# A change to a kernel

A Trainium2 kernel in Tile for eight cores. Each change is traced through the code before it is run; then its result is given, and at the end why.

## The inputs

From the reference program:

~~~python
kernel_name = 'mk_audio_tower_d1_tok_audfeat512_r4_81dd2d'
~~~

The reference program's inputs, by name, type and shape, before any split over the cores:

~~~text
x: bfloat16 [32, 125, 24]
L0_tok_W: bfloat16 [128, 120]
L0_tok_b: bfloat16 [128]
L0_tok_gamma: bfloat16 [128]
L0_tok_beta: bfloat16 [128]
L0_attn_Wq: bfloat16 [128, 128]
L0_attn_bq: bfloat16 [128]
L0_attn_Wk: bfloat16 [128, 128]
L0_attn_bk: bfloat16 [128]
L0_attn_Wv: bfloat16 [128, 128]
L0_attn_bv: bfloat16 [128]
L0_attn_Wo: bfloat16 [128, 128]
L0_attn_bo: bfloat16 [128]
L0_ffn_gate_w: bfloat16 [16, 128]
L0_ffn_re_w1: bfloat16 [16, 128, 512]
L0_ffn_re_b1: bfloat16 [16, 512]
L0_ffn_re_w2: bfloat16 [16, 512, 128]
L0_ffn_re_b2: bfloat16 [16, 128]
L0_ffn_se_w1: bfloat16 [2, 128, 512]
L0_ffn_se_b1: bfloat16 [2, 512]
L0_ffn_se_w2: bfloat16 [2, 512, 128]
L0_ffn_se_b2: bfloat16 [2, 128]
~~~

## The kernel

This version passes the check below.

~~~python
import contextlib
import ml_dtypes
import numpy as np
import concourse.bass as bass
import concourse.tile as tile
from concourse import mybir
from concourse.masks import make_identity
BF = mybir.dt.bfloat16
F32 = mybir.dt.float32
ACTF = mybir.ActivationFunctionType
OP = mybir.AluOpType
AX = mybir.AxisListType
T, NB, NT, H, F, E, SH = 121, 4, 484, 128, 512, 16, 2
PN = 2 * T
NE = E + SH
ALL8 = [list(range(8))]
def input_shard_spec():
    return {"x": (("core_a", "core_b", "hbm"), None, None)}
def _consts():
    p = np.arange(128)
    ident = np.eye(128, dtype=np.float32)
    cols = np.zeros((128, 8), np.float32)
    cols[:, 0] = (p // 16) % 2 == 0
    cols[:, 1] = (p // 16) % 2 == 1
    cols[:, 2] = -(p % 32 == 16).astype(np.float32)
    cols[:, 3] = -(p % 32 == 0).astype(np.float32)
    cols[:, 4] = p == 127
    cols[:, 5] = -0.5 * (p != 127)
    a = np.concatenate([cols, 2 * ident], 1).astype(ml_dtypes.bfloat16)
    blk = (p[:, None] // 16 == p[None, :] // 16).astype(np.float32)
    cen = ident - 1.0 / 128
    cen0 = cen.copy()
    cen0[:, 127] = 0.0
    mean = np.full((128, 128), 1.0 / 128, np.float32)
    b = np.concatenate([blk, cen, cen0, mean], 1).astype(ml_dtypes.bfloat16)
    return a, b
def kernel(tc, ins, outs):
    nc = tc.nc
    V, S, G, PE = nc.vector, nc.scalar, nc.gpsimd, nc.tensor
    out = outs[0]
    ca_np, cb_np = _consts()
    ca_d = nc.inline_tensor(ca_np, name="ca_tab")
    cb_d = nc.inline_tensor(cb_np, name="cb_tab")
    ET = mybir.EngineType
    with contextlib.ExitStack() as st:
        st.enter_context(tc.manual_schedule(engines={ET.PE, ET.Activation, ET.DVE, ET.SP, ET.Pool}))
        cp = st.enter_context(tc.sbuf_pool(name="const", bufs=1))
        wp = st.enter_context(tc.sbuf_pool(name="weights", bufs=1))
        idt = cp.tile([128, 128], BF, name="idt")
        make_identity(nc, idt[:])
        idb = idt[:]
        fr = cp.tile([T, NB, 120], BF, name="fr")
        def ldx(i):
            nc.sync.dma_start(out=fr[:, 2 * i : 2 * i + 2, :], in_=bass.AP(ins["x"][:, :, :].tensor, 6000 * i, [[24, T], [3000, 2], [1, 120]]))
        ldx(0)
        wc = cp.tile([128, 120], BF, name="wc")
        nc.scalar.dma_start(out=wc[:], in_=ins["L0_tok_W"][:, :])
        ldx(1)
        ca = cp.tile([128, 136], BF, name="ca")
        idb2 = ca[:, 8:136]
        vecs = cp.tile([128, 8], BF, name="vecs")
        def ldvec(eng, i, k):
            eng.dma_start(out=vecs[:, i : i + 1], in_=ins[k][:].rearrange("(p o) -> p o", o=1))
        ldvec(nc.scalar, 0, "L0_tok_b")
        S.preload_act_table_set("natural_log_exp_and_others")
        for i, k in enumerate(("L0_tok_gamma", "L0_tok_beta", "L0_attn_bq", "L0_attn_bk", "L0_attn_bv", "L0_attn_bo")):
            ldvec(G, i + 1, k)
        cb = cp.tile([128, 512], BF, name="cb")
        nc.sync.dma_start(out=cb[:], in_=cb_d[:, :])
        blk, cen, cen0, onem = (cb[:, 128 * i : 128 * i + 128] for i in range(4))
        wa = cp.tile([128, 4, 128], BF, name="wa")
        for i, k in enumerate("qkvo"):
            nc.sync.dma_start(out=wa[:, i, :], in_=ins["L0_attn_W" + k][:, :])
        nc.sync.dma_start(out=ca[:], in_=ca_d[:, :])
        gw = cp.tile([16, 128], BF, name="gw")
        nc.sync.dma_start(out=gw[:], in_=ins["L0_ffn_gate_w"][:, :])
        w1 = wp.tile([128, NE, F], BF, name="w1")
        w1b = wp.tile([127, NE, F], BF, name="w1b")
        w1p = wp.tile([128, NE, F], BF, name="w1p")
        w2 = wp.tile([128, NE, 4, H], BF, name="w2")
        groups = [("se", 0, 2, 0), ("re", 0, 4, 2), ("re", 4, 8, 6), ("re", 8, 12, 10), ("re", 12, 16, 14)]
        b2 = cp.tile([128, 128], BF, name="b2")
        V.memset(b2[:], 0.0)
        def load_group(pre, lo, hi, s):
            n = hi - lo
            s1 = ins[f"L0_ffn_{pre}_w1"][lo:hi]
            nc.sync.dma_start(out=w1[:, s : s + n, :], in_=s1.rearrange("e p f -> p e f"))
            nc.sync.dma_start(
                out=w1b[:, s : s + n, :],
                in_=bass.AP(s1.tensor, lo * H * F + 127 * F, [[0, 127], [H * F, n], [1, F]]),
            )
            nc.sync.dma_start(out=w1p[127:128, s : s + n, :], in_=ins[f"L0_ffn_{pre}_b1"][lo:hi, :].rearrange("(o e) f -> o e f", o=1))
            nc.sync.dma_start(
                out=w2[:, s : s + n, :, :],
                in_=ins[f"L0_ffn_{pre}_w2"][lo:hi].rearrange("e (p c) h -> p e c h", c=4),
            )
        eps = cp.tile([128, 2], F32, name="eps")
        V.memset(eps[:, 0:1], 1e-5)
        V.memset(eps[:, 1:2], 1e-6)
        nhalf = cp.tile([128, 1], F32, name="nhalf")
        V.memset(nhalf[:], -0.5)
        eps5, eps6 = eps[:, 0:1], eps[:, 1:2]
        PT = cp.tile([128, NB, 8, 128], BF, name="PT")
        V.memset(PT[:, :, :, T:128], 0.0)
        NM = cp.tile([T, NB, 256], BF, name="NM")
        V.memset(NM[:], 0.0)
        vaug = cp.tile([T, NB, 8, 17], BF, name="vaug")
        V.memset(vaug[:], 1.0)
        gbuf = [cp.tile([128, 4, 256], BF, name=f"gb{i}") for i in range(3)]
        for g in gbuf:
            V.memset(g[:, :, PN:256], 0.0)
        p2 = st.enter_context(tc.psum_pool(name="psL2", bufs=2))
        pa = st.enter_context(tc.psum_pool(name="psA", bufs=1))
        pz = st.enter_context(tc.psum_pool(name="psZ", bufs=1))
        ps = contextlib.ExitStack()
        pb = ps.enter_context(tc.psum_pool(name="psB", bufs=2))
        pc = ps.enter_context(tc.psum_pool(name="psC", bufs=2))
        def mm(o, l, r, start=True, stop=True):
            PE.matmul(o, l, r, start=start, stop=stop)
        acc0 = pz.tile([128, 4, 128], F32, tag="z", name="acc0")
        def warm(n, w=512):
            for _ in range(n):
                mm(acc0[:].rearrange("p j h -> p (j h)")[:, 0:w], idb, cb[:, 0:w])
        hv = [slice(PN * i, PN * i + PN) for i in range(2)]
        h = cp.tile([128, NT], F32, name="h")
        st6 = cp.tile([128, 2, 6], F32, name="st6")
        fT = cp.tile([120, NB, T], BF, name="fT")
        wcT = cp.tile([120, 128], BF, name="wcT")
        vf = cp.tile([128, 8], F32, name="vf")
        cf = cp.tile([128, 8], F32, name="cf")
        idf = cp.tile([128, 128], F32, name="idf")
        me, mo, ce, co, e127, lsc = (cf[:, i : i + 1] for i in range(6))
        cg_, cbe_, bq_, bk_, _, bo_ = (vf[:, i : i + 1] for i in range(1, 7))
        fps = [pb.tile([128, 2, 128], BF, tag="s", name="fps") for q in range(2)]
        wps = pc.tile([128, 128], BF, tag="n", name="wps")
        for b in range(2):
            PE.transpose(fps[0][0:120, b, 0:T], fr[:, b, :], idb[0:T, 0:T])
        PE.transpose(wps[0:120, :], wc[:], idb)
        for b in range(2):
            PE.transpose(fps[1][0:120, b, 0:T], fr[:, 2 + b, :], idb[0:T, 0:T])
        V.tensor_copy(fT[:, 0:2, :], fps[0][0:120, :, 0:T])
        V.tensor_copy(wcT[:], wps[0:120, :])
        V.tensor_copy(vf[:, 0:1], vecs[:, 0:1])
        V.tensor_copy(fT[:, 2:4, :], fps[1][0:120, :, 0:T])
        V.tensor_copy(idf[:], idb)
        for q in range(2):
            hps = p2.tile([128, PN], F32, tag="l2", name="hps")
            mm(hps[:], wcT[:], fT[:, 2 * q : 2 * q + 2, :].rearrange("p b t -> p (b t)"))
            S.activation(h[:, hv[q]], hps[:], ACTF.Relu, bias=vf[:, 0:1])
            V.bn_stats(st6[:, q, :], h[:, hv[q]])
        V.tensor_copy(w1[0:1, 0, 0:1], st6[0:1, 1, 0:1])
        stall = cp.tile([128, 8, 12], F32, name="stall")
        with tc.collective(replica_groups=ALL8, shared_outs=[stall[:]], sems=1) as cc:
            (recv,) = cc.sems
            inc = cc.remote_dma_broadcast_einops(stall[:], st6[:].rearrange("p q s -> p (q s)"), remote_sem=recv, repeat="R p f -> S p R f")
            cc.wait_inc(recv, inc, acquire=[stall[:]])
        for g in groups:
            load_group(*g)
        nc.sync.dma_start(out=b2[0:16, :], in_=ins["L0_ffn_re_b2"][:, :])
        nc.sync.dma_start(out=b2[16:18, :], in_=ins["L0_ffn_se_b2"][:, :])
        wT = cp.tile([128, 4, 128], BF, name="wT")
        wTps = pc.tile([128, 4, 128], BF, tag="n", name="wTps")
        for i in range(4):
            PE.transpose(wTps[:, i, :], wa[:, i, :], idb)
        S.activation(wT[:], wTps[:], ACTF.Copy)
        warm(2)
        gwf = cp.tile([16, 128], F32, name="gwf")
        gm = cp.tile([16, 2], F32, name="gm")
        ceng = cp.tile([128, 128], BF, name="ceng")
        cgl = cp.tile([128, 160], BF, name="cgl")
        gwh, gwl = cgl[:, 128:144], cgl[:, 144:160]
        V.tensor_copy(vf[:, 1:3], vecs[:, 1:3])
        V.tensor_scalar(ceng[:], cen, cg_, None, OP.mult)
        V.tensor_copy(cgl[:, 0:128], cen)
        V.tensor_reduce(gm[:, 0:1], gw[:], AX.X, OP.add)
        V.tensor_scalar(gm[:, 1:2], gm[:, 0:1], 1.0 / 128, None, OP.mult)
        V.tensor_scalar(gwf[:], gw[:], gm[:, 1:2], None, OP.subtract)
        bops = pb.tile([128, 2], F32, tag="s", name="bops")
        mm(bops[:, 0:1], wT[:, 3, :], vecs[:, 5:6])
        mm(bops[:, 1:2], cen, vecs[:, 2:3])
        warm(2, 256)
        gps = pb.tile([128, 16], F32, tag="s", name="gps")
        PE.transpose(gps[:], gwf[:], idf[0:16, 0:16])
        warm(3)
        bop = cp.tile([128, 2], F32, name="bop")
        V.tensor_copy(bop[:, 1:2], bops[:, 1:2])
        mv = cp.tile([128, 2], F32, name="mv")
        V.bn_aggr(mv[:], stall[:].rearrange("p r s -> p (r s)"))
        AB = cp.tile([128, 8], F32, name="AB")
        V.tensor_scalar(AB[:, 2:3], mv[:, 1:2], 1e-5, None, OP.add)
        G.tensor_tensor(AB[:, 3:4], AB[:, 2:3], nhalf[:], OP.pow)
        yb = cp.tile([128, NT], BF, name="yb")
        aT = cp.tile([128, NT], BF, name="aT")
        for p in range(2):
            if p == 0:
                V.tensor_copy(gwh, gps[:])
                V.tensor_tensor(gwl, gps[:], gwh, OP.subtract)
            V.tensor_scalar(yb[:, hv[p]], h[:, hv[p]], mv[:, 0:1], AB[:, 3:4], OP.subtract, OP.mult)
        def norm(srcs, nm, row127, lhs, bias):
            ycs, sqs, y0s, vps, lvs, rss = [], [], [], [], [], []
            for i, src in enumerate(srcs):
                yc = pb.tile([128, PN], F32, tag="s", name="yc")
                mm(yc[:], lhs, src)
                ycs.append(yc)
            for i, src in enumerate(srcs):
                sq = cp.tile([128, PN], BF, name=f"sq{nm}{i}")
                S.activation(sq[:], ycs[i][:], ACTF.Square, **bias)
                sqs.append(sq)
                if row127:
                    y0 = pb.tile([128, PN], F32, tag="s", name="y0")
                    mm(y0[:], cen0, src)
                    y0s.append(y0)
                else:
                    y0s.append(ycs[i])
            warm(1, 256)
            for i in range(len(srcs)):
                vp = pc.tile([128, PN], F32, tag="n", name="vp")
                mm(vp[:], onem, sqs[i][:])
                lv = cp.tile([128, PN], F32, name=f"lv{nm}{i}")
                rs = cp.tile([128, PN], F32, name=f"rs{nm}{i}")
                S.activation(lv[:], vp[:], ACTF.Ln, bias=eps5)
                S.activation(rs[:], lv[:], ACTF.Exp, scale=lsc if row127 else -0.5)
                rss.append(rs)
            return y0s, rss
        y0s, rss = norm([yb[:, hv[p]] for p in range(2)], "a", False, ceng[:], dict(bias=bop[:, 1:2]))
        warm(4)
        V.tensor_copy(vf[:, 3:7], vecs[:, 3:7])
        V.tensor_tensor(bop[:, 0:1], bops[:, 0:1], bo_, OP.add)
        V.tensor_tensor(AB[:, 0:1], AB[:, 3:4], cg_, OP.mult)
        V.scalar_tensor_tensor(AB[:, 1:2], mv[:, 0:1], AB[:, 0:1], cbe_, OP.mult, OP.subtract)
        V.tensor_tensor(AB[:, 4:5], bop[:, 0:1], AB[:, 1:2], OP.subtract)
        V.tensor_copy(cf[:], ca[:, 0:8])
        zz = cp.tile([128, 128], BF, name="zz")
        V.memset(zz[:], 0.0)
        W18 = cp.tile([T, 4, 128], BF, name="W18")
        V.memset(W18[:], 0.0)
        V.memset(W18[:, :, 16:18], 0.5)
        xk = cp.tile([T, 2, 128], BF, name="xk")
        V.memset(xk[:], 1.0)
        wTs = cp.tile([128, 4, 128], BF, name="wTs")
        V.memset(wTs[:], 0.0)
        res = [cp.tile([128, n, H], BF, name=f"res{i}") for i, n in enumerate((2, 1, 1))]
        for r_ in res:
            V.memset(r_[:], 0.0)
        def ln1(p):
            V.scalar_tensor_tensor(aT[:, hv[p]], y0s[p][:], bop[:, 1:2], rss[p][:], OP.add, OP.mult)
        yres = cp.tile([128, NT], F32, name="yres")
        kT = cp.tile([128, NT], BF, name="kT")
        qT = cp.tile([128, NT], BF, name="qT")
        ks = cp.tile([128, NT], F32, name="ks")
        kr = cp.tile([128, NT], BF, name="kr")
        qh = cp.tile([128, NT], BF, name="qh")
        km = [cp.tile([128, NT], BF, name=f"km{i}") for i in range(2)]
        qm = [cp.tile([128, NT], BF, name=f"qm{i}") for i in range(2)]
        qa = [cp.tile([128, NT], BF, name=f"qa{i}") for i in range(2)]
        otok = cp.tile([T, NB, 128], BF, name="otok")
        orec = cp.tile([T, NB, 8], F32, name="orec")
        oT = cp.tile([128, NT], BF, name="oT")
        h2 = cp.tile([128, NT], F32, name="h2")
        h2b = cp.tile([128, NT], BF, name="h2b")
        h2l = cp.tile([128, NT], BF, name="h2l")
        xT = cp.tile([128, NT], BF, name="xT")
        kqs = [None, None]
        def kq_mm(p):
            kps = p2.tile([128, PN], F32, tag="l2", name="kps")
            mm(kps[:], wT[:, 1, :], aT[:, hv[p]])
            qps = pb.tile([128, PN], F32, tag="s", name="qps")
            mm(qps[:], wT[:, 0, :], aT[:, hv[p]])
            kqs[p] = (kps, qps)
        def k_relu(p):
            V.tensor_scalar(kT[:, hv[p]], kqs[p][0][:], bk_, 0.0, OP.add, OP.max)
        def ksum(p):
            ksps = pc.tile([128, PN], F32, tag="n", name="ksps")
            mm(ksps[:], blk, kT[:, hv[p]])
            S.activation(qT[:, hv[p]], kqs[p][1][:], ACTF.Relu, bias=bq_)
            S.activation(ks[:, hv[p]], ksps[:], ACTF.Ln, bias=eps6)
            S.activation(kr[:, hv[p]], ks[:, hv[p]], ACTF.Exp, scale=-1.0)
        def km_make(p):
            for i, (m, cc_) in enumerate(((me, ce), (mo, co))):
                V.tensor_scalar(km[i][:, hv[p]], kT[:, hv[p]], m, cc_, OP.mult, OP.add)
        def qm_make(p):
            V.tensor_tensor(qh[:, hv[p]], qT[:, hv[p]], kr[:, hv[p]], OP.mult)
            for i, m in enumerate((me, mo)):
                V.tensor_scalar(qm[i][:, hv[p]], qh[:, hv[p]], m, None, OP.mult)
        ln1(0)
        kq_mm(0)
        k_relu(0)
        ksum(0)
        ln1(1)
        kq_mm(1)
        k_relu(1)
        ksum(1)
        vps = []
        for p in range(2):
            vps.append(p2.tile([128, 2, 128], F32, tag="l2", name="vps"))
            for b in range(2):
                mm(vps[p][0:T, b, :], aT[:, (2 * p + b) * T : (2 * p + b + 1) * T], wT[:, 2, :])
        qm_make(0)
        km_make(0)
        for p in range(2):
            S.activation(vaug[:, 2 * p : 2 * p + 2, :, 0:16], vps[p][0:T, :, :].rearrange("p b (h d) -> p b h d", d=16), ACTF.Copy)
        S.activation(yres[:], h[:], ACTF.Identity, bias=AB[:, 4:5], scale=AB[:, 0:1])
        def scores_mm(p, g):
            sp = (pc if g % 2 else pb).tile([128, 2, 2, 128], F32, tag="n" if g % 2 else "s", name="sp")
            r = slice(32 * g, 32 * g + 32)
            for par in range(2):
                for b in range(2):
                    c = slice((2 * p + b) * T, (2 * p + b + 1) * T)
                    PE.matmul(sp[0:T, b, par, 0:T], qm[par][r, c], kT[r, c], start=True, stop=True, tile_position=(32 * g, 0))
            return sp
        def scores_max(p, g, sp):
            V.tensor_reduce(NM[:, 2 * p : 2 * p + 2, 32 * g + 16 : 32 * g + 129 : 112], sp[0:T, :, :, 0:T], AX.X, OP.max)
        def scores(p, g):
            scores_max(p, g, scores_mm(p, g))
        nmp = [None, None]
        def tmax(p):
            nmp[p] = nmps = pa.tile([128, 2, 2, 128], BF, tag="m", name="nmps")
            for par in range(2):
                for b in range(2):
                    PE.transpose(nmps[:, par, b, 0:T], NM[:, 2 * p + b, par * 128 : par * 128 + 128], idb[0:T, 0:T])
        def addmax(p):
            nmps = nmp[p]
            for par in range(2):
                V.tensor_tensor(
                    qa[par][:, hv[p]].rearrange("p (b t) -> p b t", b=2),
                    nmps[:, par, :, 0:T],
                    qm[par][:, hv[p]].rearrange("p (b t) -> p b t", b=2),
                    OP.add,
                )
        def probs(p, g):
            probs_exp(p, g, probs_mm(p, g))
        def probs_mm(p, g):
            sp = (pa if g == 2 else p2).tile([128, 2, 2, 128], F32, tag="m" if g == 2 else "l2", name="sp2")
            r = slice(32 * g, 32 * g + 32)
            for par in range(2):
                for b in range(2):
                    c = slice((2 * p + b) * T, (2 * p + b + 1) * T)
                    PE.matmul(sp[0:T, b, par, 0:T], km[par][r, c], qa[par][r, c], start=True, stop=True, tile_position=(32 * g, 0))
            return sp
        def probs_exp(p, g, sp):
            S.activation(PT[0:T, 2 * p : 2 * p + 2, 2 * g : 2 * g + 2, 0:T], sp[0:T, :, :, 0:T], ACTF.Exp)
        ops = [None, None]
        def pv(p, g):
            if g == 0:
                ops[p] = (pa if p else pc).tile([128, 2, 8, 17], F32, tag="m" if p else "n", name="ops")
            for hh in (2 * g, 2 * g + 1):
                for b in range(2):
                    mm(ops[p][:, b, hh, :], PT[0:T, 2 * p + b, hh, :], vaug[:, 2 * p + b, hh, :])
        def ao1(p):
            bs = slice(2 * p, 2 * p + 2)
            V.reciprocal(orec[:, bs, :], ops[p][0:T, :, :, 16])
            V.tensor_tensor(
                otok[:, bs, :].rearrange("p b (h d) -> p b h d", d=16),
                ops[p][0:T, :, :, 0:16],
                orec[:, bs, :].unsqueeze(3).to_broadcast([T, 2, 8, 16]),
                OP.mult,
            )
        def ao2a(p):
            otps = (pa if p else pc).tile([128, 2, 128], BF, tag="m" if p else "n", name="otps")
            for b in range(2):
                PE.transpose(otps[:, b, 0:T], otok[:, 2 * p + b, :], idb[0:T, 0:T])
            return otps
        def ao2b(p, otps):
            V.tensor_copy(oT[:, hv[p]].rearrange("c (b t) -> c b t", b=2), otps[:, :, 0:T])
        def ao2(p):
            ao2b(p, ao2a(p))
        wop = [None, None]
        def wop_mm(p):
            wop[p] = (pa if p else pc).tile([128, PN], F32, tag="m" if p else "n", name="wops")
            mm(wop[p][:], wT[:, 3, :], oT[:, hv[p]])
        def h2b_add(p):
            V.tensor_tensor(h2b[:, hv[p]], wop[p][:], yres[:, hv[p]], OP.add)
        def ao3(p):
            wop_mm(p)
            h2b_add(p)
        def h2f1(i, p=1):
            if i == 0:
                V.tensor_tensor(h2[:, hv[p]], wop[p][:], yres[:, hv[p]], OP.add)
            else:
                V.tensor_tensor(h2l[:, hv[p]], h2[:, hv[p]], h2b[:, hv[p]], OP.subtract)
        def h2f(p):
            h2f1(0, p)
            h2f1(1, p)
        def jv(t, p):
            return t[:, hv[p]].rearrange("c (j q) -> c j q" if p else "c (q j) -> c j q", j=2)
        ln = [None, None]
        def ln2b(p):
            y0, rs = ln[p]
            V.scalar_tensor_tensor(
                xT[:, hv[p]].rearrange("c (j q) -> c q j", j=2),
                y0[:].rearrange("c (q j) -> c q j", j=2),
                e127,
                rs[:].rearrange("c (q j) -> c q j", j=2),
                OP.add,
                OP.mult,
            )
        wg = cp.tile([T, 4, 16], F32, name="wg")
        gt = [{n: cp.tile([T, 2, 16], F32, name=f"{n}{p}") for n in ("z", "msk", "th", "den", "ex")} for p in range(2)]
        for p in range(2):
            gt[p]["t8"] = cp.tile([T, 2, 8], F32, name=f"t8{p}")
            gt[p]["sm"] = cp.tile([T, 2], F32, name=f"sm{p}")
            gt[p]["vs"] = cp.tile([T, 4], F32, name=f"vs{p}")
        lgps = [None, None]
        def logits(p):
            lgps[p] = (pa if p else p2).tile([T, 2, 16], F32, tag="m" if p else "l2", name="lgp")
            for j in range(2):
                hb, hl = jv(h2b, p)[:, j, :], jv(h2l, p)[:, j, :]
                mm(lgps[p][:, j, :], hb, gwh, True, False)
                mm(lgps[p][:, j, :], hl, gwh, False, False)
                mm(lgps[p][:, j, :], hb, gwl, False, True)
        def var_tok(p, sq):
            vt = (pa if p else p2).tile([T, 2], F32, tag="m" if p else "l2", name="vt")
            for j in range(2):
                mm(vt[:, j : j + 1], sq[:].rearrange("c (q j) -> c j q", j=2)[:, j, :], onem[:, 0:1])
            return vt
        def bc(ap):
            return ap.to_broadcast([T, 2, 16])
        def gate(p):
            d = gt[p]
            z, msk, th, den, ex, t8, sm, vs = (d[n][:] for n in ("z", "msk", "th", "den", "ex", "t8", "sm", "vs"))
            def mx(j):
                V.max(t8[:, j, :], lgps[p][:, j, :])
            return dict(
                m0=lambda: mx(0),
                m1=lambda: mx(1),
                z1=lambda: V.tensor_tensor(z, lgps[p][:], bc(t8[:, :, 0:1]), OP.subtract),
                msk=lambda: V.tensor_tensor(msk, lgps[p][:], bc(t8[:, :, 3:4]), OP.is_ge),
                zr=lambda: V.tensor_tensor(z, z, bc(vs[:, 2:4].unsqueeze(2)), OP.mult),
                th=lambda: S.activation(th, z, ACTF.Tanh, scale=0.5),
                den=lambda: V.tensor_scalar(den, th, -1.0, 1.0, OP.mult, OP.add),
                rec=lambda: V.reciprocal(den, den),
                ex=lambda: V.scalar_tensor_tensor(ex, th, 1.0, den, OP.add, OP.mult),
                exm=lambda: V.tensor_tensor(ex, ex, msk, OP.mult),
                sm=lambda: V.tensor_reduce(sm, ex, AX.X, OP.add),
                smr=lambda: V.reciprocal(sm, sm),
                z2=lambda: V.scalar_tensor_tensor(z, ex, -1.0, bc(sm.unsqueeze(2)), OP.add, OP.mult),
                wg=lambda: V.tensor_tensor(wg[:, 2 * p : 2 * p + 2, :], ex, bc(sm.unsqueeze(2)), OP.mult),
                w18=lambda: V.tensor_copy(W18[:, 2 * p : 2 * p + 2, 0:16], wg[:, 2 * p : 2 * p + 2, :]),
            )
        g0, g1 = gate(0), gate(1)
        def run(g, names):
            for n in names.split():
                g[n]()
        def zero(p):
            mm(acc0[:, 2 * p : 2 * p + 2, :], zz[:], cb[:, 0:256], True, False)
        def racc(p):
            for j in range(2):
                for t in (h2b, h2l):
                    mm(acc0[0:T, 2 * p + j, :], jv(t, p)[:, j, :], idb2, False, False)
        for g in range(4):
            scores(0, g)
        yrt = cp.tile([T, 2, 128], F32, name="yrt")
        yps = pa.tile([128, 2, 128], F32, tag="m", name="yps")
        for j in range(2):
            PE.transpose(yps[0:T, j, :], jv(yres, 1)[:, j, :], idf[:])
        S.activation(yrt[:], yps[0:T, :, :], ACTF.Copy)
        tmax(0)
        qm_make(1)
        sc = [scores_mm(1, g) for g in range(2)]
        addmax(0)
        scores_max(1, 0, sc[0])
        probs(0, 0)
        scores_max(1, 1, sc[1])
        probs(0, 1)
        probs(0, 2)
        scores(1, 2)
        sc3 = scores_mm(1, 3)
        probs(0, 3)
        scores_max(1, 3, sc3)
        km_make(1)
        for g in range(4):
            pv(0, g)
        ao1(0)
        tmax(1)
        addmax(1)
        otps0 = ao2a(0)
        probs(1, 0)
        ao2b(0, otps0)
        probs(1, 1)
        ao3(0)
        probs(1, 2)
        yc = pb.tile([128, PN], F32, tag="s", name="yc")
        mm(yc[:], cen, h2b[:, hv[0]])
        sp13 = probs_mm(1, 3)
        sq = cp.tile([128, PN], BF, name="sqb0")
        S.activation(sq[:], yc[:], ACTF.Square)
        probs_exp(1, 3, sp13)
        h2f(0)
        vp = pc.tile([128, PN], F32, tag="n", name="vp")
        mm(vp[:], onem, sq[:])
        y0 = pb.tile([128, PN], F32, tag="s", name="y0")
        mm(y0[:], cen0, h2b[:, hv[0]])
        lv = cp.tile([128, PN], F32, name="lvb0")
        rs0 = cp.tile([128, PN], F32, name="rsb0")
        S.activation(lv[:], vp[:], ACTF.Ln, bias=eps5)
        S.activation(rs0[:], lv[:], ACTF.Exp, scale=lsc)
        vt0 = var_tok(0, sq)
        S.activation(gt[0]["vs"][:, 0:2], vt0[:], ACTF.Ln, bias=eps5[0:T, :])
        S.activation(gt[0]["vs"][:, 2:4], gt[0]["vs"][:, 0:2], ACTF.Exp, scale=-0.5)
        logits(0)
        warm(2, 128)
        zero(0)
        racc(0)
        ln[0] = [y0, rs0]
        S.preload_act_table_set("gelu_and_others")
        ln2b(0)
        run(g0, "m0 m1 z1 zr msk")
        g0["th"]()
        for s in range(NE):
            G.tensor_tensor(w1p[0:127, s, :], w1[0:127, s, :], w1b[:, s, :], OP.subtract)
        ps.close()
        p1 = st.enter_context(tc.psum_pool(name="psL1", bufs=2))
        def gate3(p):
            w18ps = pa.tile([128, 2, 128], BF, tag="m", name="w18ps")
            for j in range(2):
                PE.transpose(w18ps[:, j, 0:T], W18[:, 2 * p + j, :], idb[0:T, 0:T])
            V.tensor_copy(wTs[:, 2 * p : 2 * p + 2, 0:T], w18ps[:, :, 0:T])
        acc = [cp.tile([T, 2, 128], F32, name=f"acc{p}") for p in range(2)]
        W = 2
        allr = [cp.tile([128, 8, 2 * H], BF, name="allr0")[:]] + [cp.tile([128 // W, 8, W * H], BF, name=f"allr{i}")[:] for i in (1, 2)]
        ov = out[:, :, :].rearrange("a t h -> (a t h)").rearrange("(r q f) -> q r f", r=8, q=2)
        LAST = 3
        units = [(s, 0, (0, 1)) for s in range(NE)] + [(s, 1, (0, 1)) for s in range(NE - LAST)]
        units += [(s, 1, (j,)) for j in range(2) for s in range(NE - LAST, NE)]
        def l1(u, between=None):
            s, p, js = units[u]
            n = T * len(js)
            c0 = PN * p + T * js[0]
            w1v = w1p[:, s, :].rearrange("k (p c) -> k c p", c=4)
            lp = p1.tile([128, 4, 256], F32, tag="l1", name="lp")
            for c in range(4):
                mm(lp[:, c, 0:n], w1v[:, c, :], xT[:, c0 : c0 + n])
                if between and c == 1:
                    between()
            S.activation(gbuf[u % 3][:, :, 0:n], lp[:, :, 0:n], ACTF.Gelu)
        def l2(u, o, first, last):
            s, p, js = units[u]
            gb = gbuf[u % 3]
            for i in range(len(js)):
                for c in range(4):
                    mm(o[:, i, :], gb[:, c, i * T : i * T + 128], w2[:, s, c, :], first and c == 0, last and c == 3 and (first or i == 1))
        ccs = []
        def finish(i):
            if i == 0:
                ccs.append(st.enter_context(tc.collective(replica_groups=ALL8, shared_outs=allr, sems=3)))
            cc = ccs[0]
            inc = cc.remote_dma_broadcast_einops(
                allr[i],
                res[i][:].rearrange("p j h -> p (j h)"),
                remote_sem=cc.sems[i],
                repeat="R (a w) f -> S a R (w f)" if i else "R p f -> S p R f",
                sizes=dict(w=W) if i else None,
            )
            cc.wait_inc(cc.sems[i], inc, acquire=[allr[i]])
            if i == 0:
                nc.sync.dma_start(out=ov[0].rearrange("r (p f) -> p r f", p=T), in_=allr[0][0:T, :, :])
            else:
                g = T // W
                o = ov[1][:, (i - 1) * T * H : i * T * H]
                nc.sync.dma_start(out=o[:, 0 : g * W * H].rearrange("r (a f) -> a r f", a=g), in_=allr[i][0:g, :, :])
                (nc.sync if i == 1 else nc.scalar).dma_start(out=o[:, g * W * H :].unsqueeze(0), in_=allr[i][g : g + 1, :, 0:H])
        def b2add(p):
            ob = pa.tile([128, 2, 128], F32, tag="m", name="ob")
            for j in range(2):
                mm(ob[:, j, :], wTs[:, 2 * p + j, :], b2[:], True, True)
            V.tensor_tensor(acc[p][:], ob[0:T, :, :], acc[p][:], OP.add)
        sqt = cp.tile([T, 2, 128], BF, name="sqt")
        lg1 = cp.tile([T, 2, 16], F32, name="lg1")
        pair1 = {}
        def p1_wo():
            for j in range(2):
                mm(acc0[0:T, 2 + j, :], jv(oT, 1)[:, j, :], wT[:, 3, :])
        def p1_res():
            V.tensor_tensor(acc[1][:], acc0[0:T, 2:4, :], yrt[:], OP.add)
        def p1_y():
            pair1["y"] = y = pa.tile([T, 2, 160], F32, tag="m", name="y1")
            for j in range(2):
                mm(y[:, j, :], jv(h2b, 1)[:, j, :], cgl[:], True, False)
                mm(y[:, j, 144:160], jv(h2l, 1)[:, j, :], gwh, False, True)
            vs = gt[1]["vs"]
            for j in range(2):
                S.activation(sqt[:, j, :], y[:, j, 0:128], ACTF.Square, scale=128.0**-0.5, accum_out=vs[:, j : j + 1])
            V.tensor_copy(lg1[:], y[:, :, 128:144])
            V.tensor_tensor(lg1[:], y[:, :, 144:160], lg1[:], OP.add)
            lgps[1] = lg1
            run(g1, "m0 m1")
        def p1_var():
            vs = gt[1]["vs"]
            V.tensor_scalar(vs[:, 0:2], vs[:, 0:2], 1e-5, None, OP.add)
            G.tensor_tensor(vs[:, 2:4], vs[:, 0:2], nhalf[0:T, :].to_broadcast([T, 2]), OP.pow)
        def p1_x():
            rst = gt[1]["vs"][:, 2:4]
            V.tensor_tensor(xk[:, :, 0:127], pair1["y"][:, :, 0:127], rst.unsqueeze(2).to_broadcast([T, 2, 127]), OP.mult)
        def p1_xt():
            xps = pa.tile([128, 2, 128], BF, tag="m", name="xps")
            for j in range(2):
                PE.transpose(xps[:, j, 0:T], xk[:, j, :], idb[0:T, 0:T])
            V.tensor_copy(xT[:, hv[1]].rearrange("c (j q) -> c j q", j=2), xps[:, :, 0:T])
        def gate0_end():
            otps1 = ao2a(1)
            run(g0, "ex exm")
            ao2b(1, otps1)
            run(g0, "sm smr wg")
        r1 = lambda names: lambda: run(g1, names)
        wops1 = lambda: wop_mm(1)
        steps = {
            1: lambda: run(g0, "den rec"),
            2: gate0_end,
            6: lambda: (wops1(), h2b_add(1)),
            7: lambda: (p1_wo(), h2f1(0), h2f1(1)),
            8: p1_res,
            9: p1_y,
            10: lambda: (p1_var(), run(g1, "z1 msk"), g0["w18"]()),
            11: p1_x,
            12: r1("zr"),
            13: lambda: (p1_xt(), run(g1, "den rec")),
            14: r1("ex sm"),
            15: lambda: (gate3(0), run(g1, "smr z2")),
            16: r1("den rec"),
            17: lambda: b2add(0),
            18: r1("ex exm"),
            19: r1("sm smr wg"),
            21: r1("w18"),
            23: lambda: gate3(1),
            25: lambda: b2add(1),
        }
        tanh_after = {2: g0, 14: g1, 17: g1}
        def l1x(u, step):
            if u < len(units):
                l1(u, step)
                if u in tanh_after:
                    tanh_after[u]["th"]()
        l1(0)
        l1(1)
        for g in range(4):
            pv(1, g)
        run(g0, "den rec ex sm smr z2")
        ao1(1)
        for u, (s, p, js) in enumerate(units):
            l1x(u + 2, steps.get(u))
            if s < 2 and p == 0:
                l2(u, acc0[:, 0:2, :], False, s == 1)
                if s == 1:
                    V.tensor_scalar(acc[0][:], acc0[0:T, 0:2, :], 0.5, None, OP.mult)
            else:
                o = (pa if u == 4 else p2).tile([128, 2, 128], F32, tag="m" if u == 4 else "l2", name="o")
                l2(u, o, True, True)
                for i, j in enumerate(js):
                    if s < NE - 1:
                        dst = acc[p][:, j, :]
                    else:
                        dst = res[0][0:T, j, :] if p == 0 else res[1 + j][0:T, 0, :]
                    w = 0.5 if s < 2 else wg[:, 2 * p + j, s - 2 : s - 1]
                    V.scalar_tensor_tensor(dst, o[0:T, i, :], w, acc[p][:, j, :], OP.mult, OP.add)
                if s == NE - 1:
                    finish(0 if p == 0 else 1 + js[0])
~~~

## The check

Each version is built for the chip and then run in the instruction-level simulator with its race detector on. The run must end, and the outputs must be finite and agree with the reference within bounds. A version can fail by a data race, a semaphore race, a deadlock, NaN or inf, wrong values, a read of memory that it has not written, or a refusal by the build. The simulator fills memory that was never written with NaN and refuses most reads of bytes that still belong to an earlier tile. Tile gives a tile its slot at its first write; tiles of one tag take their slots in the order in which the code first writes them, while other ready work may be reordered; a deadlock over slots is found when the kernel is built. The race detector takes semaphore waits and drains, with what follows from them, as order. Queue order serves between TensorE's matmuls and transposes, except in the row-tile case below; on another engine it does not order a compute instruction's write after an earlier compute instruction's read, whatever the distance. It also counts as data races, when nothing orders them, two engines on one PSUM bank and 32-partition quadrant, reads included; two matmuls from different row tiles of one tiling mode into one bank and quadrant; and two Pool instructions in which different Q7 cores both read or both write the same 16 partitions, the cores being counted from each operand's start partition. A wait on an engine's compute instruction covers its earlier compute instructions. Most reads of SBUF or PSUM bytes last written under another tensor's name are refused, padding included.

## Change 1, to the kernel above

~~~diff
--- before.py
+++ after.py
@@ -106,7 +106,7 @@
         V.memset(NM[:], 0.0)
         vaug = cp.tile([T, NB, 8, 17], BF, name="vaug")
         V.memset(vaug[:], 1.0)
-        gbuf = [cp.tile([128, 4, 256], BF, name=f"gb{i}") for i in range(3)]
+        gbuf = [cp.tile([128, 4, 256], BF, name=f"gb{i}") for i in range(4)]
         for g in gbuf:
             V.memset(g[:, :, PN:256], 0.0)
         p2 = st.enter_context(tc.psum_pool(name="psL2", bufs=2))
@@ -181,14 +181,15 @@
         warm(2, 256)
         gps = pb.tile([128, 16], F32, tag="s", name="gps")
         PE.transpose(gps[:], gwf[:], idf[0:16, 0:16])
-        warm(3)
+        warm(2)
+        warm(1, 160)
         bop = cp.tile([128, 2], F32, name="bop")
         V.tensor_copy(bop[:, 1:2], bops[:, 1:2])
         mv = cp.tile([128, 2], F32, name="mv")
         V.bn_aggr(mv[:], stall[:].rearrange("p r s -> p (r s)"))
         AB = cp.tile([128, 8], F32, name="AB")
-        V.tensor_scalar(AB[:, 2:3], mv[:, 1:2], 1e-5, None, OP.add)
-        G.tensor_tensor(AB[:, 3:4], AB[:, 2:3], nhalf[:], OP.pow)
+        S.activation(AB[:, 2:3], mv[:, 1:2], ACTF.Ln, bias=eps5)
+        S.activation(AB[:, 3:4], AB[:, 2:3], ACTF.Exp, scale=-0.5)
         yb = cp.tile([128, NT], BF, name="yb")
         aT = cp.tile([128, NT], BF, name="aT")
         for p in range(2):
@@ -230,6 +231,9 @@
         V.scalar_tensor_tensor(AB[:, 1:2], mv[:, 0:1], AB[:, 0:1], cbe_, OP.mult, OP.subtract)
         V.tensor_tensor(AB[:, 4:5], bop[:, 0:1], AB[:, 1:2], OP.subtract)
         V.tensor_copy(cf[:], ca[:, 0:8])
+        bqm = cp.tile([128, 2], F32, name="bqm")
+        V.tensor_tensor(bqm[:, 0:1], bq_, me, OP.mult)
+        V.tensor_tensor(bqm[:, 1:2], bq_, mo, OP.mult)
         zz = cp.tile([128, 128], BF, name="zz")
         V.memset(zz[:], 0.0)
         W18 = cp.tile([T, 4, 128], BF, name="W18")
@@ -246,10 +250,9 @@
             V.scalar_tensor_tensor(aT[:, hv[p]], y0s[p][:], bop[:, 1:2], rss[p][:], OP.add, OP.mult)
         yres = cp.tile([128, NT], F32, name="yres")
         kT = cp.tile([128, NT], BF, name="kT")
-        qT = cp.tile([128, NT], BF, name="qT")
+        qT = [cp.tile([128, NT], BF, name=f"qT{i}") for i in range(2)]
         ks = cp.tile([128, NT], F32, name="ks")
         kr = cp.tile([128, NT], BF, name="kr")
-        qh = cp.tile([128, NT], BF, name="qh")
         km = [cp.tile([128, NT], BF, name=f"km{i}") for i in range(2)]
         qm = [cp.tile([128, NT], BF, name=f"qm{i}") for i in range(2)]
         qa = [cp.tile([128, NT], BF, name=f"qa{i}") for i in range(2)]
@@ -272,22 +275,23 @@
         def ksum(p):
             ksps = pc.tile([128, PN], F32, tag="n", name="ksps")
             mm(ksps[:], blk, kT[:, hv[p]])
-            S.activation(qT[:, hv[p]], kqs[p][1][:], ACTF.Relu, bias=bq_)
+            for i, m in enumerate((me, mo)):
+                S.activation(qT[i][:, hv[p]], kqs[p][1][:], ACTF.Relu, bias=bqm[:, i : i + 1], scale=m)
             S.activation(ks[:, hv[p]], ksps[:], ACTF.Ln, bias=eps6)
             S.activation(kr[:, hv[p]], ks[:, hv[p]], ACTF.Exp, scale=-1.0)
         def km_make(p):
             for i, (m, cc_) in enumerate(((me, ce), (mo, co))):
                 V.tensor_scalar(km[i][:, hv[p]], kT[:, hv[p]], m, cc_, OP.mult, OP.add)
         def qm_make(p):
-            V.tensor_tensor(qh[:, hv[p]], qT[:, hv[p]], kr[:, hv[p]], OP.mult)
-            for i, m in enumerate((me, mo)):
-                V.tensor_scalar(qm[i][:, hv[p]], qh[:, hv[p]], m, None, OP.mult)
+            for i in range(2):
+                V.tensor_tensor(qm[i][:, hv[p]], qT[i][:, hv[p]], kr[:, hv[p]], OP.mult)
         ln1(0)
         kq_mm(0)
         k_relu(0)
         ksum(0)
         ln1(1)
         kq_mm(1)
+        km_make(0)
         k_relu(1)
         ksum(1)
         vps = []
@@ -296,7 +300,6 @@
             for b in range(2):
                 mm(vps[p][0:T, b, :], aT[:, (2 * p + b) * T : (2 * p + b + 1) * T], wT[:, 2, :])
         qm_make(0)
-        km_make(0)
         for p in range(2):
             S.activation(vaug[:, 2 * p : 2 * p + 2, :, 0:16], vps[p][0:T, :, :].rearrange("p b (h d) -> p b h d", d=16), ACTF.Copy)
         S.activation(yres[:], h[:], ACTF.Identity, bias=AB[:, 4:5], scale=AB[:, 0:1])
@@ -476,8 +479,9 @@
         otps0 = ao2a(0)
         probs(1, 0)
         ao2b(0, otps0)
+        wop_mm(0)
         probs(1, 1)
-        ao3(0)
+        h2b_add(0)
         probs(1, 2)
         yc = pb.tile([128, PN], F32, tag="s", name="yc")
         mm(yc[:], cen, h2b[:, hv[0]])
@@ -522,20 +526,26 @@
         LAST = 3
         units = [(s, 0, (0, 1)) for s in range(NE)] + [(s, 1, (0, 1)) for s in range(NE - LAST)]
         units += [(s, 1, (j,)) for j in range(2) for s in range(NE - LAST, NE)]
+        U1 = 2 * NE - LAST
+        def gslot(u):
+            return u % 3 if u < U1 + 2 else 3 if u == U1 + 2 else (u - 1) % 3
         def l1(u, between=None):
             s, p, js = units[u]
             n = T * len(js)
             c0 = PN * p + T * js[0]
             w1v = w1p[:, s, :].rearrange("k (p c) -> k c p", c=4)
-            lp = p1.tile([128, 4, 256], F32, tag="l1", name="lp")
+            if u == U1 + 2:
+                lp = pa.tile([128, 4, 128], F32, tag="m", name="lps")
+            else:
+                lp = p1.tile([128, 4, 256], F32, tag="l1", name="lp")
             for c in range(4):
                 mm(lp[:, c, 0:n], w1v[:, c, :], xT[:, c0 : c0 + n])
                 if between and c == 1:
                     between()
-            S.activation(gbuf[u % 3][:, :, 0:n], lp[:, :, 0:n], ACTF.Gelu)
+            S.activation(gbuf[gslot(u)][:, :, 0:n], lp[:, :, 0:n], ACTF.Gelu)
         def l2(u, o, first, last):
             s, p, js = units[u]
-            gb = gbuf[u % 3]
+            gb = gbuf[gslot(u)]
             for i in range(len(js)):
                 for c in range(4):
                     mm(o[:, i, :], gb[:, c, i * T : i * T + 128], w2[:, s, c, :], first and c == 0, last and c == 3 and (first or i == 1))
@@ -637,7 +647,9 @@
         run(g0, "den rec ex sm smr z2")
         ao1(1)
         for u, (s, p, js) in enumerate(units):
-            l1x(u + 2, steps.get(u))
+            l1x(u + (2 if u < U1 else 3), steps.get(u))
+            if u == U1 - 1:
+                l1x(u + 3, None)
             if s < 2 and p == 0:
                 l2(u, acc0[:, 0:2, :], False, s == 1)
                 if s == 1:
~~~

### Trace

1. The hunks, in order.
   - `gbuf` grows from three to four tiles `[128, 4, 256]` BF. The loop `for g in gbuf: V.memset(g[:, :, PN:256], 0.0)` is unchanged.
   - `warm(3)` becomes `warm(2)` plus `warm(1, 160)`, on `acc0`.
   - `AB[:, 2:3]` and `AB[:, 3:4]` are now made by ScalarE with Ln and Exp, where VectorE add and Pool pow made them.
   - A new tile `bqm` `[128, 2]` F32 gets `bq_*me` and `bq_*mo`.
   - `qT` becomes two tiles and `qh` goes. `ksum` writes both with Relu, with a pointer scale and bias, and `qm_make` is one multiply per tile.
   - `km_make(0)` moves ahead of `k_relu(1)`.
   - `wop_mm(0)` moves ahead of `probs(1, 1)`, and `h2b_add(0)` stays behind it.
   - `gslot` replaces `u % 3`. Unit `U1 + 2` takes its `lp` from `pa`, tag "m", and units from `U1 + 2` on are issued one step earlier.

2. AB. `S.activation(AB[:, 2:3], mv[:, 1:2], ACTF.Ln, bias=eps5)` gives ln(var + 1e-5), and Exp at scale -0.5 gives (var + 1e-5)^-0.5, the value that pow gave. `eps5` is memset by VectorE long before, and `mv` comes from `bn_aggr`. Both functions sit in the set named by the preload; the Trainium skill's page on ScalarE lists exp and ln together there. Could the second activation read a stale `AB[:, 2:3]`? The dependency is within tracked tiles, so a semaphore is generated. `nhalf` keeps its reader in `p1_var`. This closes.

3. `warm(1, 160)` reads `cb[:, 0:160]`, inside 512 columns, and writes 160 columns of `acc0`, whose bank is restarted later by `zero`. Closed.

4. `bqm`. `vf[:, 3:7]` is copied from `vecs` earlier in that block, and `cf` is copied from `ca` on the line just above the new ones. So `bq_`, `me` and `mo` are written under their own names before the first read. Both inputs of each VectorE multiply start at partition 0. Relu(m*q + m*bq) with m equal to 0 or 1 equals m*Relu(q + bq). Multiplying by `kr` afterwards gives the former `qm`, up to bf16 rounding of a product with 0 or 1, which adds nothing. Scale and bias are `[128, 1]` F32 operands, which ScalarE takes. No reader of `qh` remains in the printed code.

5. `km_make(0)` early. It reads `kT[:, hv[0]]`, written by `k_relu(0)`, and `me, ce, mo, co` from `cf`. It holds no PSUM tile, so VectorE merely does it before `k_relu(1)`. Is a slot held in a cycle? `kps` of half 1 is already first written, and `ksum(1)` only waits for `k_relu(1)`, which waits for nothing later. Closed.

6. `wop_mm(0)` early. Tag "n", two slots, in first-write order: `sc[1]`, `sc3`, `ops[0]`, `otps0`, `wops`, `vp`. `wops` needs the slot of `ops[0]`, freed by `ao1(0)`, earlier in the code. `vp` needs that of `otps0`, freed by `ao2b(0)`. `oT` is written by `ao2b(0)` before. TensorE waits for VectorE there, and VectorE waits only for `tmax(1)`, issued before. No cycle.

7. The units by number. NE = 18, LAST = 3: units 0 to 17 are half 0, 18 to 32 are half 1 with both j, 33 to 35 are j = 0 with s = 15, 16, 17, and 36 to 38 are j = 1. `U1` = 36 - 3 = 33. Issue of `l1`: trip 31 issues 33; trip 32 issues 34 and then 35; trip 33 issues 36, trip 34 issues 37, trip 35 issues 38; later trips exceed `len(units)`. Each unit is issued once, before its `l2`.

8. Slots: 31→1, 32→2, 33→0, 34→1, 35→3, 36→2, 37→0, 38→1. Is a slot rewritten ahead of its reader? Unit 36 (slot 2) is issued in trip 33, after `l2(32)`. Unit 37 (slot 0) comes in trip 34, after `l2(33)`. Unit 38 (slot 1) comes in trip 35, after `l2(34)`. Producer and consumer use the same `gslot`, so the rotation is consistent.

9. PSUM for unit 35: `[128, 4, 128]` F32 is 2048 bytes, one bank, equal to the largest earlier "m" tile. The last earlier "m" user is `ob` of `b2add(1)` in step 25, read by VectorE then. Outputs `lp[:, c, 0:121]` fit in 128 columns. Closed.

10. Contents of slot 3. Who writes its bytes before `l2(35)` reads them? The writers of `gbuf[3]` are the memset on `[:, :, 242:256]` and one Gelu, `S.activation(gbuf[gslot(u)][:, :, 0:n], lp[:, :, 0:n], ACTF.Gelu)`, for u = 35 only. There `js = (0,)`, so n = 121 and columns 0 to 120 are written. Columns 121 to 241 have no writer.
    The reader is `mm(o[:, i, :], gb[:, c, i * T : i * T + 128], ...)` with i = 0, which takes columns 0 to 127 for each c. So columns 121 to 127, 7 columns × 4 blocks × 128 partitions, are read unwritten.

11. Do slots 0 to 2 have the same gap? Units 0, 1 and 2 write n = 242 columns there, so columns 121 to 127 hold finite leftovers of earlier units when 33, 34 and 36 to 38 run. Only the new slot never sees a two-j unit. `cp` has one buffer and `gb3` has its own address, so nothing else fills those bytes under its name.

12. Where do they go? As the stationary operand, columns 121 to 127 become output partitions 121 to 127 of `o`. The accumulate takes `o[0:T, i, :]`, partitions 0 to 120, so the final values would stay clean. The read itself is made by the matmul on all 128 columns, however, and the NaN fill would then sit in PSUM rows 121 to 127. The check fails a version for a matmul's read of memory it has not written, whether or not the value is used.

13. Space: growth is 2048 bytes for `gb3` and 8 for `bqm`, padding aside, with `qT` and `qh` cancelling. PSUM after `ps.close()` is 2 + 1 + 1 + 4 banks, eight, as lps shares the "m" bank. The big weight tiles take about 72 KiB, so the total is far from the limit.

14. Weighing: ordering, slots and arithmetic all close. The one fault, certain on every schedule, is the read of columns 121 to 127 of `gbuf[3]` in `l2(35)`. It should be met as an unwritten read; a NaN report is the less likely label. The forecast is a failure by reading never-written memory.

Verdict before the run: it reads memory that it has not written, or goes out of bounds (chance of passing: 5 in 100).

### Result

The version read memory that it had not written, or went out of bounds.

~~~text
concourse.bass_interp.WorkerFailure: Worker process crashed during simulation: 1 (exit code 1), 2 (exit code 1), 3 (exit code 1), 4 (exit code 1), 5 (exit code 1), 6 (exit code 1), 7 (exit code 1), 8 (exit code 1)
Worker 1 raised RuntimeError: Attempt to read data for sbuf tensor gb3_152 (id: 27) accessed memory that's partially uninitialized
(The other workers' errors are in this exception's `raised`, and on stderr.)
~~~

## Trying a fix

Step 10 of the trace found this fault. The message's sbuf tensor gb3_152 is `gbuf[3]`, and "partially uninitialized" fits its columns 121 to 127: only unit 35 fills that slot, with n = 121, while its `l2` reads 128 columns.

~~~diff
--- before.py
+++ after.py
@@ -110,4 +110,5 @@
         for g in gbuf:
             V.memset(g[:, :, PN:256], 0.0)
+        V.memset(gbuf[3][:, :, T:128], 0.0)
         p2 = st.enter_context(tc.psum_pool(name="psL2", bufs=2))
         pa = st.enter_context(tc.psum_pool(name="psA", bufs=1))
~~~

The new memset writes columns 121 to 127 of all four blocks and the Gelu of unit 35 writes 0 to 120, so the 128 columns that `l2(35)` reads all have a writer. The two ranges are disjoint, no space is added, and the zeros reach only rows 121 to 127 of `o`, which nothing reads. The remaining risk is a later fault in the last units or a race that the early stop hid; the slot and bank counts speak against it. Chance of passing: 90 in 100.

The patched version passed the check.

The pass confirms that the four blocks of columns 121 to 127 were the gap and that no later fault stopped the run. The patch cures the read by supplying its missing writer, adds no wait between units, and keeps every part of the change, at the price of one memset. By the code the used outputs are what they would have been without it; the patched version was not run on a chip.

## Why change 1 failed

The rule is the check's: a matmul's read of memory that was never written is refused, whether or not the value is used. The same 128-column read by one-j units stands in the kernel before the change. There every slot had first held units with `n` = 242, which left finite values behind.

On a chip those stationary columns give only output partitions 121 to 127 of `o`, and the accumulation reads `o[0:T, i, :]`, partitions 0 to 120. By the code no output depends on them; a chip was not run.

The trace in hindsight. The forecast was right. Step 10 decided it, and step 11 rightly named the two-j units as what filled the other slots.

Step 6 is incomplete in "Tag "n", two slots, in first-write order: `sc[1]`, `sc3`, `ops[0]`". Earlier tiles, among them those of `scores(0, 1)` and `scores(0, 3)`, come before on that tag; the stretch from `sc[1]` on is right. Its "VectorE waits only for `tmax(1)`" is false: `ao1(0)` also waits for the matmuls of `pv(0, g)`, and `ao2b(0)` for the transposes of `ao2a(0)`. All of these are issued before `wop_mm(0)`, so there is still no cycle, as the pass of the patched version bears out.

Step 5's "`ksum(1)` only waits for `k_relu(1)`" is too narrow as well: its Relu activations also depend on the `qps` matmul and on `bqm`, and `ksps` needs a slot of tag "n" that an earlier tile held. All of these come earlier in the code, so its conclusion stands.

The first run settles step 14's doubt in favour of an unwritten-read refusal over a NaN report. No step rested on left-out lines.

To carry over. When a rotating set of buffers gains a slot, list what writes it, iterations and initial memsets alike, and check that together they cover every column the reader takes, since in the old slots wider iterations may have filled the padding that a narrower one leaves.
